# A change to a kernel

A Trainium2 kernel in raw Bass. Each change is traced through the code before it is run; then its result is given, and at the end why.

## The inputs

From the reference program:

~~~python
kernel_name = 'mk_decoder_preln_d1_seqx_r4_f9e012'
~~~

The reference program's inputs, by name, type and shape:

~~~text
x: float32 [1, 2048, 256]
ctx_1024: float32 [1, 1601, 256]
mask_BxSxS2_bf1: bool [1, 2048, 1601]
L0_attn_Wq: float32 [256, 256]
L0_attn_bq: float32 [256]
L0_attn_Wv: float32 [256, 256]
L0_attn_bv: float32 [256]
L0_attn_anomaly_matrix: float32 [256, 256]
L0_xattn_Wq: float32 [256, 256]
L0_xattn_Wkv: float32 [256, 512]
L0_xattn_Wo: float32 [256, 256]
L0_ffn_W1: float32 [4, 256, 1024]
L0_ffn_b1: float32 [4, 1024]
L0_ffn_W2: float32 [4, 1024, 256]
L0_ffn_b2: float32 [4, 256]
L0_ffn_Wg: float32 [256, 4]
L0_ffn_bg: float32 [4]
~~~

## The kernel

This version passes the check below. Parts that the changes do not touch are left out, as marked.

~~~python
from contextlib import ExitStack
import numpy as np
import concourse.bass as bass
from concourse import mybir
ALU = mybir.AluOpType
ACT = mybir.ActivationFunctionType
AX = mybir.AxisListType
F32 = mybir.dt.float32
F32R = mybir.dt.float32r
F16 = mybir.dt.float16
BF16 = mybir.dt.bfloat16
U8 = mybir.dt.uint8
I32 = mybir.dt.int32
U32 = mybir.dt.uint32
P = 128
N = 2048
D = 256
C = D // P
T = N // P
M = 1601
H = 4
HD = D // H
KB = 402
MP = 4 * KB
MC = -(-M // P)
MLAST = M - (MC - 1) * P
NB = N // 512
E = 4
DF = 1024
FC = DF // P
EPS = 1e-5
PAD_BIAS = -3.38e38
MAX_CAP = 3.0e38
MASKED = 3.4e38
REGION = N + P
SPARE = E * REGION
REC = D + 4
BLOCKS = T + E - 1
XROWS = SPARE + E * P
V_TOP = 4096.0
SELF_TOP = 16384.0
P_TOP = 16384.0
XHALF = 2 * 512
RING = 4
NOBODY = 65536.0
WE = 2 * C * DF
NG = -(-MC // 4)
XG = [range(4 * g, min(4 * g + 4, MC)) for g in range(NG)]
BANKS = {("x", 2, 2): 0, ("x", 2, 3): 1, ("xn",): 2, ("x", 3, 0): 0, ("xq",): 2, ("qs",): 2,
# ... lines 50 to 53 left out
def stage_of(use):
    if use[0] in ("s", "sum"):
        return 0
    if use[0] in ("xn", "xq", "qs") or (use[0] == "x" and (use[1] < 2 or use[1:] in ((2, 0), (2, 1)))):
        return 1
    return 2
def build(nc, io):
    with ExitStack() as ctx:
        emit(nc, io, ctx)
def emit(nc, io, ctx):
    def sb(name, shape, dt, on=None):
        return (on or ctx).enter_context(nc.sbuf_tensor(name, shape, dt))
    def sem(name):
        return ctx.enter_context(nc.semaphore(name))
    u_dram = nc.dram_tensor("u_dram", [T, P, 2 * C, P], F32, kind="Internal").ap()
    rows_dram = nc.dram_tensor("rows_dram", [XROWS, REC], F32, kind="Internal").ap()
    w1_dram = nc.dram_tensor("w1_dram", [2, T, P, 512], F32, kind="Internal").ap()
    w2_dram = nc.dram_tensor("w2_dram", [2, T, P, 512], F32, kind="Internal").ap()
    scores = ctx.enter_context(nc.psum_tensor("scores", [P, 4, 512], F32))
    flip = ctx.enter_context(nc.psum_tensor("flip", [P, 3, 512], F32))
    self_out = flip[:, 2, :]
    cross_out = ctx.enter_context(nc.psum_tensor("cross_out", [P, 512], F32))
    ident = sb("ident", [P, P], F32)
# ... lines 77 to 96 left out
    over = sb("over", [P, E, T], F32)
# ... lines 98 to 120 left out
    exp_self = sb("exp_self", [P, N], F32, keep)
    ps_self = sb("ps_self", [P, 4, 2, 512], F16, keep)
    constants_set = sem("constants_set")
    x_rows_loaded = [sem(f"x_rows_loaded{g}") for g in range(4)]
    biases_loaded = sem("biases_loaded")
    pro = ExitStack()
    w_raw = sb("w_raw", [P, 3, C, D], F32, pro)
    w_self = sb("w_self", [P, 3, 2, C, D], F32R, pro)
    x_all = sb("x_all", [P, T, D], F32, pro)
    mixed = sb("mixed", [P, 2, 2, C, D], F32R, pro)
    mixed_bias = sb("mixed_bias", [P, 2, C], F32, pro)
    bv_parts = sb("bv_parts", [1, 2, D], F32R, pro)
    one_row = sb("one_row", [1, P], F32R, pro)
    u_out = sb("u_out", [P, 4, 2 * C, P], F32R, pro)
    v_tmp = sb("v_tmp", [P, 2, D], F32, pro)
    v_bound = sb("v_bound", [P, 6], F32, pro)
    bound16 = sb("bound16", [P, 1], BF16, pro)
    stats_pro = sb("stats_pro", [P, T, 6], F32, pro)
    mv_pro = sb("mv_pro", [P, T, 2], F32, pro)
    var_eps = sb("var_eps", [P, T], F32, pro)
    rstd_pro = sb("rstd_pro", [P, T], F32, pro)
# ... lines 142 to 145 left out
    bq_col = sb("bq_col", [P, C], F32, pro)
    bv_row = sb("bv_row", [P, D], F32, pro)
    pro.close()
    keys_cross = sb("keys_cross", [P, 2, H, MP], F32R, keep)
    vals_cross = sb("vals_cross", [P, MC, H, 2, HD], F16, keep)
    pro2 = ExitStack()
    w2_raw = sb("w2_raw", [P, 4, C, D], F32, pro2)
    wk_dup = sb("wk_dup", [P, 2, C, H, 2, HD], F32R, pro2)
    wv_cross = sb("wv_cross", [P, 2, C, D], F32R, pro2)
    ctx_raw = sb("ctx_raw", [P, C, KB], F32, pro2)
    ctx_t = sb("ctx_t", [P, 2, C, MP], F32R, pro2)
    v_f32 = sb("v_f32", [P, MC, D], F32, pro2)
    v_max = sb("v_max", [P, 2, 4], F32, pro2)
    v_top = sb("v_top", [P, 2], F32, pro2)
    pro2.close()
    loop = ExitStack()
# ... lines 162 to 219 left out
    mixed_lo = sem("mixed_lo")
    bias_mixed = sem("bias_mixed")
    mixed_bias_set = sem("mixed_bias_set")
    pro_u_ready = sem("pro_u_ready")
    u_hi_ready = sem("u_hi_ready")
    u_lo_ready = sem("u_lo_ready")
    u_stored = sem("u_stored")
    pro_v_ready = sem("pro_v_ready")
    bv_hi = sem("bv_hi")
    bv_parts_set = sem("bv_parts_set")
    pro_v_hi = sem("pro_v_hi")
    bound_step = sem("bound_step")
    bound_summed = sem("bound_summed")
    bound_rooted = sem("bound_rooted")
    self_scale_step = sem("self_scale_step")
    pro_v_lo = sem("pro_v_lo")
    prologue_done = sem("prologue_done")
    cross_w_loaded = sem("cross_w_loaded")
    cross_w_hi = sem("cross_w_hi")
    cross_w_lo = sem("cross_w_lo")
    ctx_loaded = sem("ctx_loaded")
    ctx_hi = sem("ctx_hi")
    ctx_lo = sem("ctx_lo")
    cross_k_ready = sem("cross_k_ready")
    cross_k_hi = sem("cross_k_hi")
    cross_k_lo = sem("cross_k_lo")
    cross_v_ready = sem("cross_v_ready")
# ... lines 247 to 352 left out
    def bank(use):
        return BANKS[use]
    GROUPS = N // 512
    def value_chunks(n):
        return range(MC * n // (2 * H), MC * (n + 1) // (2 * H))
    block = ctx.enter_context(nc.Block())
    CONSTANTS = 15
    MIDDLE = 5
    def run_pipeline(eng, body, tiles=1):
        for j in (0, 1, 2):
            body(j, j)
        with eng.Fori(3, T - tiles, tiles) as j:
            for n in range(tiles):
                body(j + n, MIDDLE)
        for j in (T - 1, T, T + 1):
            body(j, j)
    def run_blocks(eng, body):
        for b in range(RING + 1):
            body(b, b)
        with eng.Fori(RING + 1, BLOCKS - 1 - RING, RING) as b:
            for n in range(RING):
                body(b + n, RING + 1 + n)
        for b in (BLOCKS - 2, BLOCKS - 1, BLOCKS):
            body(b, b)
    @block.sync
    def _(sp):
        x_rows = io["x"].rearrange("(t p) d -> p t d", p=P)
        sp.dma_start(x_all[:, 0:4, :], x_rows[:, 0:4, :]).then_inc(x_rows_loaded[0], 16)
        for n, w in enumerate(("WqT", "WvT", "AT")):
            sp.dma_start(w_raw[:, n, :, :], io[w].rearrange("(c p) n -> p c n", p=P)).then_inc(self_w_loaded, 16)
        for g in range(1, 4):
            sp.dma_start(x_all[:, 4 * g:4 * g + 4, :], x_rows[:, 4 * g:4 * g + 4, :]).then_inc(x_rows_loaded[g], 16)
        sp.dma_start(bq_col[:, :], io["bq"].rearrange("(c p) -> p c", p=P), allow_slow_non_contiguous=True).then_inc(biases_loaded, 16)
        sp.dma_start(bv_row[:, :], bass.AP(io["bv"].tensor, 0, [[0, P], [1, D]])).then_inc(biases_loaded, 16)
        sp.dma_start(bg_row[:, :], bass.AP(io["bg"].tensor, 0, [[0, P], [1, E]])).then_inc(biases_loaded, 16)
        sp.dma_start(wg[:, :, :], io["Wg"].rearrange("(c p) e -> p c e", p=P)).then_inc(biases_loaded, 16)
        wkv = io["Wkv"].rearrange("(c p) n -> p c n", p=P)
        sp.dma_start(w2_raw[:, 0, :, :], wkv[:, :, 0:D]).then_inc(cross_w_loaded, 16)
        sp.dma_start(w2_raw[:, 1, :, :], wkv[:, :, D:2 * D]).then_inc(cross_w_loaded, 16)
        sp.dma_start(w2_raw[:, 2, :, :], io["xWq"].rearrange("(c p) n -> p c n", p=P)).then_inc(cross_w_loaded, 16)
        sp.dma_start(w2_raw[:, 3, :, :], io["Wo"].rearrange("(c p) n -> p c n", p=P)).then_inc(cross_w_loaded, 16)
        def store_u(g):
            sp.wait_ge(u_lo_ready, C * (g + 1))
            sp.wait_ge(u_hi_ready, C * (g + 1))
            sp.dma_start(u_dram[4 * g:4 * g + 4].rearrange("t p c s -> p t c s"), u_out[:, :, :, :].bitcast(F32)).then_inc(u_stored, 16)
        ctx_v = io["ctxT"].rearrange("(c p) m -> p c m", p=P)
        for g in range(GROUPS):
            lo, hi = g * KB, min((g + 1) * KB, M)
            if g:
                sp.wait_ge(ctx_lo, g)
            sp.dma_start(ctx_raw[:, :, 0:hi - lo], ctx_v[:, :, lo:hi]).then_inc(ctx_loaded, 16)
            if g:
                store_u(g - 1)
        store_u(GROUPS - 1)
        sp.wait_ge(u_stored, 16 * GROUPS)
        sp.wait_ge(cross_w_lo, 4)
        def loads_a(t):
            sp.dma_start(u_tile[:, :, :].bitcast(F32), u_dram[bass.ds(t, 1), :, :, :].rearrange("a p c s -> p (a c) s")).then_inc(u_loaded, 16)
        def loads_x(t):
            sp.dma_start(x_tile[:, :], io["x"][bass.ds(t * P, P), :]).then_inc(x_loaded, 16)
        def loads_m(t):
            sp.dma_start(mask_tile[:, :], io["mask"][bass.ds(t * P, P), :]).then_inc(mask_loaded, 16)
        w1_pieces = io["W1"].rearrange("e (q r) (s f) -> (e q) (r s) f", q=4, s=2)
        w2_pieces = io["W2"].rearrange("e (q r p) d -> (e q) p r d", q=4, p=P)
        def load_piece(t):
            sp.dma_start(w_piece[:, 0, :].bitcast(F32), w1_pieces[bass.ds(t, 1), :, :].rearrange("a p f -> p (a f)")).then_inc(piece_loaded, 16)
            sp.dma_start(w_piece[:, 1, :].bitcast(F32).rearrange("p (r d) -> p r d", r=2),
                         w2_pieces[bass.ds(t, 1), :, :, :].rearrange("a p r d -> p (a r) d")).then_inc(piece_loaded, 16)
        def keep_piece(t):
            for part, held in ((0, w_high), (1, w_piece)):
                sp.dma_start(w1_dram[part, bass.ds(t, 1), :, :].rearrange("a p f -> p (a f)"), held[:, 0, :].bitcast(F32)).then_inc(piece_kept, 16)
                sp.dma_start(w2_dram[part, bass.ds(t, 1), :, :].rearrange("a p f -> p (a f)"), held[:, 1, :].bitcast(F32)).then_inc(piece_kept, 16)
        regions = rows_dram[0:SPARE, :].rearrange("(e b p) c -> b p e c", e=E, p=P)
        def first_pads():
            sp.dma_start(regions[0, :, :, :], pads[:, :].unsqueeze(1).broadcast_to([P, E, REC])).then_inc(pads_out, 16)
        def pad_block(t):
            sp.wait_ge(pads_out, 16 * t)
            sp.dma_start(regions[bass.ds(t, 1), :, :, :].rearrange("a p e c -> p (a e) c"),
                         pads[:, :].unsqueeze(1).broadcast_to([P, E, REC])).then_inc(pads_out, 16)
# ... lines 432 to 462 left out
        def load_w1(e):
            whole = w1s[:, e * WE:(e + 1) * WE].bitcast(F32).rearrange("p (two c f) -> p two c f", two=2, c=C)
            for part in range(2):
                sp.dma_start(whole[:, part, :, :], w1_parts[part, e, :, :, :].rearrange("c p f -> p c f")).then_inc(w1_loaded, 16)
        def load_w2(e):
            whole = w2s[:, e * WE:(e + 1) * WE].bitcast(F32).rearrange("p (two q f) -> p two q f", two=2, q=4)
            for part in range(2):
                sp.dma_start(whole[:, part, :, :], w2_parts[part, e, :, :, :].rearrange("q p f -> p q f")).then_inc(w2_loaded, 16)
# ... lines 471 to 487 left out
        def load_rows(b, k):
            if k >= 1:
                sp.wait_ge(rows_loaded, 16 * b)
            row = sp.value_load(table[0:1, 0, bass.ds(b, 1)], min_val=0, max_val=XROWS - P)
            sp.dma_start(rows[:, k % RING, :], rows_dram[bass.ds(row, P), :]).then_inc(rows_loaded, 16)
        for b in range(2):
            load_rows(b, b)
        def blocks(b, k):
            if k < BLOCKS - 2:
                if k >= 2:
                    sp.wait_ge(f_base, b - 1)
                    sp.wait_ge(f_who, b - 1)
                load_rows(b + 2, k + 2)
# ... lines 501 to 596 left out
            def norm(b, k):
                pool.wait_ge(f_eps, b + 1)
                pool.tensor_tensor(rs_f[:, 1:2], rs_f[:, 0:1], minus_half[:, 0:1], ALU.pow).then_inc(f_rstd, 1)
                if k >= RING:
                    pool.wait_ge(f_stored, 16 * (b - RING + 1))
                pool.wait_ge(rows_loaded, 16 * (b + 1))
                pool.tensor_copy(who[:, k % RING, :], rows[:, k % RING, D:D + 1]).wait_op(constants_set, CONSTANTS, "sem-ge").then_inc(f_who, 1)
# ... lines 604 to 619 left out
    def _(pe):
        def three(out, lhs, rhs, first=True, last=True):
            n = 0
            for c in range(C):
                for a, b in ((0, 0), (0, 1), (1, 0)):
                    mm = pe.matmul(out, lhs(a, c), rhs(b, c), start=(n == 0 and first), stop=(n == 3 * C - 1 and last))
                    n += 1
            return mm
        def self_u(g):
            for o in range(C):
                if g == 0:
                    pe.wait_ge(mixed_lo, 2)
                pe.wait_ge(pro_xt_lo, C * (g + 1))
                if g:
                    pe.wait_ge(u_lo_ready, C * (g - 1) + o + 1)
                three(scores[:, o, :], lambda a, c: mixed[:, 1, a, c, o * P:(o + 1) * P],
                      lambda b, c: keys_self[:, b, c, g * 512:(g + 1) * 512]).then_inc(pro_u_ready, 1)
        pe.wait_ge(constants_set, CONSTANTS)
        def flip_x_pro(g):
            for c in range(C):
                if g:
                    pe.wait_ge(rows_scaled, 4 * (g + 1))
                    pe.wait_ge(pro_xt_lo, C * (g - 1) + c + 1)
                for n in range(4):
                    if g == 0:
                        pe.wait_ge(rows_scaled, n + 1)
                    tr = pe.transpose(flip[:, c, n * P:(n + 1) * P], x_all[:, 4 * g + n, c * P:(c + 1) * P], ident[:, :])
                tr.then_inc(pro_flipped, 1)
# ... lines 648 to 652 left out
        pe.wait_ge(bound_step, 2)
        pe.matmul(scores[:, 3, 0:1], ones[:, :], bound16[:, :], start=True, stop=True).then_inc(bound_summed, 1)
        flip_x_pro(0)
        pe.wait_ge(biases_loaded, 64)
# ... lines 657 to 664 left out
                       lambda b, c: w_self[:, 0, b, c, :])
        mm.then_inc(mixed_ready, 1)
        def self_v(g):
            for n in range(4):
                if g == 0:
                    pe.wait_ge(self_w_lo, 3)
                    pe.wait_ge(bv_parts_set, 2)
                    pe.wait_ge(bound_step, 3)
                pe.wait_ge(pro_xt_lo, C * (g + 1))
                if g and n % 2 == 0:
                    pe.wait_ge(pro_v_lo, 2 * (g - 1) + n // 2 + 1)
                out = scores[:, 2 + n // 2, (n % 2) * D:(n % 2 + 1) * D]
                for part in range(2):
                    pe.matmul(out, one_row[:, :], bv_parts[:, part, :], start=(part == 0), stop=False)
                three(out, lambda a, c: keys_self[:, a, c, (4 * g + n) * P:(4 * g + n + 1) * P],
                      lambda b, c: w_self[:, 1, b, c, :], first=False).then_inc(pro_v_ready, 1)
        self_v(0)
        pe.wait_ge(mixed_lo, 1)
        for o in range(C):
            mm = three(scores[:, 0, o * D:(o + 1) * D], lambda a, c: mixed[:, 0, a, c, o * P:(o + 1) * P],
# ... lines 685 to 702 left out
        for m in range(MC):
            rows = P if m < MC - 1 else MLAST
            if m == 0:
                pe.wait_ge(cross_w_lo, 2)
            pe.wait_ge(ctx_lo, (m * P + rows - 1) // KB + 1)
            if m >= 2:
                pe.wait_ge(cross_v_copied, m - 1)
            three(flip[0:rows, m % 2, 0:D], lambda a, c: ctx_t[:, a, c, m * P:m * P + rows],
                  lambda b, c: wv_cross[:, b, c, :]).then_inc(cross_v_ready, 1)
        for g in range(4):
            for h in range(H):
                if g:
                    pe.wait_ge(cross_k_lo, H * (g - 1) + h + 1)
                elif h < 2:
                    pe.wait_ge(u_lo_ready, C * GROUPS)
                else:
                    pe.wait_ge(pro_v_lo, 2 * GROUPS)
                three(scores[:, h, 0:KB], lambda a, c: wk_dup[:, a, c, h, :, :],
                      lambda b, c: ctx_t[:, b, c, g * KB:(g + 1) * KB]).then_inc(cross_k_ready, 1)
        pe.wait_ge(cross_k_lo, 4 * H)
        def self_scores(j, k, n):
            if n == 0:
                pe.wait_ge(u_loaded, 16 * (j + 1))
            if k >= 2:
                pe.wait_ge(cross_max_half if n < 2 else cross_max_ready, 4 * (j - 1))
            elif k == 1:
                pe.wait_ge(self_exp, 1 + n // 2)
            three(scores[:, n, :], lambda a, c: u_tile[:, a * C + c, :],
                  lambda b, c: keys_self[:, b, c, n * 512:(n + 1) * 512]).then_inc(scores_ready, 1)
        def self_flip(j, k, g):
            use = ("s", g)
            if g % 2 == 0:
                pe.wait_ge(self_exp, 2 * j + g // 2 + 1)
            for n in range(4):
                m = 4 * g + n
                tr = pe.transpose(flip[:, bank(use), n * P:(n + 1) * P], exp_self[:, m * P:(m + 1) * P], ident[:, :])
            tr.then_inc(self_flipped, 1)
        def self_values(j, k, g):
            pe.wait_ge(self_p_lo, 4 * j + g + 1)
            for n in range(4):
                m = 4 * g + n
                for a, b in ((0, 0), (0, 1), (1, 0)):
                    mm = pe.matmul(self_out[:, 0:D], ps_self[:, g, a, n * P:(n + 1) * P], vals_self[:, m, b, :],
                                   start=(m == 0 and a == 0 and b == 0), stop=(m == T - 1 and a == 1))
            mm.then_inc(self_p_used, 1)
        def cross_scores(j, k, h, half):
            if h == 0 and half == 0:
                pe.wait_ge(qt_ready, j)
            if h == 0 and k < T:
                pe.wait_ge(self_exp, 2 * j + half + 1)
            if h > 0 or k >= T:
                pe.wait_ge(cross_max_ready if half else cross_max_half, 4 * (j - 1) + h)
            for n in (2 * half, 2 * half + 1):
                for part in range(2):
                    mm = pe.matmul(scores[:, n, 0:KB], qt[:, h, :], keys_cross[:, part, h, n * KB:(n + 1) * KB],
                                   start=(part == 0), stop=(part == 1))
            mm.then_inc(cross_scores_ready, 1)
        def cross_flip(j, k, h, g):
            use = ("x", h, g)
            t = j - stage_of(use)
            if g % 2 == 0:
                pe.wait_ge(cross_exp_ready, 8 * t + 2 * h + g // 2 + 1)
            for n, m in enumerate(XG[g]):
                rows = P if m < MC - 1 else MLAST
                tr = pe.transpose(flip[0:rows, bank(use), n * P:(n + 1) * P], exp_cross[:, h % 2, m * P:m * P + rows], ident[:, :])
            tr.then_inc(cross_flipped, 1)
        def cross_values(j, k, h, g):
            t = j - (2 if (h, g) in ((2, 0), (2, 1)) else stage_of(("x", h, g)))
            pe.wait_ge(cross_p_lo, 16 * t + 4 * h + g + 1)
            if h == 0 and g == 0 and k >= 2:
                pe.wait_ge(o_summed, t)
            for n, m in enumerate(XG[g]):
                rows = P if m < MC - 1 else MLAST
                pe.matmul(cross_out[:, h * P:(h + 1) * P], ps_cross[0:rows, g, 0, n * P:(n + 1) * P],
                          vals_cross[0:rows, m, h, :, :], start=(m == 0), stop=False, skip_group_check=True)
                mm = pe.matmul(cross_out[:, h * P:h * P + HD], ps_cross[0:rows, g, 1, n * P:(n + 1) * P],
                               vals_cross[0:rows, m, h, 0, :], start=False, stop=(m == MC - 1), skip_group_check=True)
            mm.then_inc(cross_p_used, 1)
        def small(use, j, k, ready, value, filled, work):
            pe.wait_ge(ready, value)
            work(flip[:, bank(use), :]).then_inc(filled, 1)
        def flip_row(src):
            def work(out):
                for c in range(C):
                    tr = pe.transpose(out[:, c * P:(c + 1) * P], src[:, c * P:(c + 1) * P], ident[:, :])
                return tr
            return work
        def flip_queries(out):
            for h in range(H):
                tr = pe.transpose(out[:, h * P:(h + 1) * P], qs[:, h, :, :].bitcast(F32), ident[:, :])
            return tr
        def gate(out):
            for c in range(C):
                mm = pe.matmul(out[:, 0:E], x3t[:, c, :], wg[:, c, :], start=(c == 0), stop=(c == C - 1))
            return mm
        def rank(out):
            pe.matmul(out[:, 0:E], below[:, :], onehot16[:, :], start=True, stop=True)
            return pe.matmul(out[:, E:2 * E], ones[:, :], onehot16[:, :], start=True, stop=True)
# ... lines 801 to 959 left out
        def warm(count):
            for n in range(count):
                pe.transpose(scores[:, 3, 0:P], ident[:, :], ident[:, :])
# ... lines 963 to 965 left out
        def flip_x(b, k):
            pe.wait_ge(f_xn, b + 1)
            for c in range(C):
                tr = pe.transpose(self_out[:, c * P:(c + 1) * P], xn_f[:, c * P:(c + 1) * P], ident[:, :])
            tr.then_inc(f_x_flipped, 1)
# ... lines 971 to 1006 left out
    def _(act):
        def copy(out, in_, **kw):
            return act.activation(out, in_, ACT.Copy, **kw)
        act.wait_ge(self_w_loaded, 16 * 3)
        copy(w_self[:, 2, 0, :, :], w_raw[:, 2, :, :]).then_inc(self_w_hi, 1)
        act.wait_ge(wq_flipped, 1)
        copy(w_self[:, 0, 0, :, :], scores[:, 0, :].rearrange("p (c n) -> p c n", c=C)).then_inc(self_w_hi, 1)
        copy(w_self[:, 1, 0, :, :], w_raw[:, 1, :, :]).then_inc(self_w_hi, 1)
        def u_hi(g):
            for o in range(C):
                act.wait_ge(pro_u_ready, C * g + o + 1)
                if g:
                    act.wait_ge(u_stored, 16 * g)
                act.wait_ge(mixed_bias_set, 2)
                act.activation(u_out[:, :, o, :], scores[:, o, :].rearrange("p (t s) -> p t s", t=4), ACT.Identity,
                               bias=mixed_bias[:, 1, o:o + 1]).then_inc(u_hi_ready, 1)
        def xt_hi_pro(g):
            for c in range(C):
                act.wait_ge(pro_flipped, C * g + c + 1)
                copy(keys_self[:, 0, c, g * 512:(g + 1) * 512], flip[:, c, :]).then_inc(pro_xt_hi, 1)
        def v_hi(g):
            for n in range(2):
                act.wait_ge(pro_v_ready, 4 * g + 2 * n + 2)
                act.wait_ge(self_scale_step, 2)
                act.activation(vals_self[:, 4 * g + 2 * n:4 * g + 2 * n + 2, 0, :],
                               scores[:, 2 + n, :].rearrange("p (m d) -> p m d", m=2), ACT.Copy,
                               scale=self_scale[:, 0:1]).then_inc(pro_v_hi, 1)
        xt_hi_pro(0)
        act.wait_ge(biases_loaded, 64)
        copy(bv_parts[:, 0, :], bv_row[0:1, :]).then_inc(bv_hi, 1)
        act.wait_ge(mixed_ready, 1)
        copy(mixed[:, 0, 0, :, :], scores[:, 1, :].rearrange("p (c n) -> p c n", c=C)).then_inc(mixed_hi, 1)
        v_hi(0)
        act.wait_ge(mixed_ready, 2)
        copy(mixed[:, 1, 0, :, :], scores[:, 0, :].rearrange("p (c n) -> p c n", c=C), scale=1.0 / 16.0).then_inc(mixed_hi, 1)
        for g in range(GROUPS):
            if g:
# ... lines 1044 to 1047 left out
            if g == 0:
                act.wait_ge(cross_w_loaded, 64)
                for dup in range(2):
                    copy(wk_dup[:, 0, :, :, dup, :], w2_raw[:, 0, :, :].rearrange("p c (h d) -> p c h d", h=H)).then_inc(cross_w_hi, 1)
                for n, w in ((1, wv_cross), (2, wq_cross), (3, wo_cross)):
                    copy(w[:, 0, :, :], w2_raw[:, n, :, :]).then_inc(cross_w_hi, 1)
            act.wait_ge(ctx_loaded, 16 * (g + 1))
            act.wait_ge(v_scale_step, 1)
            copy(ctx_t[:, 0, :, g * KB:min((g + 1) * KB, M)], ctx_raw[:, :, 0:min(KB, M - g * KB)]).then_inc(ctx_hi, 1)
        for m in range(MC):
            rows = P if m < MC - 1 else MLAST
            act.wait_ge(cross_v_ready, m + 1)
            act.wait_ge(v_pool_step, 1)
            copy(v_f32[0:rows, m, :], flip[0:rows, m % 2, 0:D]).then_inc(cross_v_copied, 1)
        act.wait_ge(u_stored, 16 * GROUPS)
        act.wait_ge(u_lo_ready, C * GROUPS)
        act.wait_ge(pro_v_lo, 2 * GROUPS)
        for g in range(4):
            for h in range(H):
                act.wait_ge(cross_k_ready, H * g + h + 1)
                copy(keys_cross[:, 0, h, g * KB:(g + 1) * KB], scores[:, h, 0:KB]).then_inc(cross_k_hi, 1)
                if g >= 2:
                    for m in value_chunks(H * (g - 2) + h):
                        act.wait_ge(v_scale_step, 4)
                        act.activation(vals_cross[:, m, :, 0, :], v_f32[:, m, :].rearrange("p (h d) -> p h d", h=H), ACT.Copy,
                                       scale=v_scale[:, 0:1]).then_inc(cross_v_hi, 1)
        copy(barrier[:, 0:1], ident[:, 0:1]).then_inc(prologue_done, 1)
        act.wait_ge(prologue_done, 3)
        def piece_high(j):
            act.wait_ge(piece_loaded, 32 * (j + 1))
            copy(w_high[:, :, :], w_piece[:, :, :].bitcast(F32)).then_inc(piece_hi, 1)
        def cross_hi(j, k, h, g):
            use = ("x", h, g)
            t = j - stage_of(use)
            act.wait_ge(cross_flipped, 16 * t + 4 * h + g + 1)
            if h + g + k > 3 + 0:
                pass
            w = len(XG[g]) * P
            rows = P if g < NG - 1 else MLAST
            if not (k == 1 and h == 0):
                act.wait_ge(cross_p_used, 16 * t + 4 * h + g - 3)
            copy(ps_cross[0:rows, g, 0, 0:w], flip[0:rows, bank(use), 0:w]).then_inc(cross_p_hi, 1)
        def self_hi(j, k, g):
            act.wait_ge(self_flipped, 4 * j + g + 1)
            if k >= 1:
                act.wait_ge(self_p_used, 4 * j + g - 3)
            copy(ps_self[:, g, 0, :], flip[:, bank(("s", g)), :], scale=P_TOP).then_inc(self_p_hi, 1)
        def body(j, k):
            a, b, c = k < T, 1 <= k <= T, k >= 2
            if c:
                cross_hi(j, k, 2, 2)
            if b:
                act.wait_ge(xn_flipped, j)
                copy(xt[:, 0, :, :], flip[:, bank(("xn",)), 0:D].rearrange("p (c s) -> p c s", c=C)).then_inc(xt_hi, 1)
            if c:
                cross_hi(j, k, 2, 3)
            if a:
                piece_high(j)
            if b:
                act.wait_ge(q_ready, j)
                if k >= 2:
                    act.wait_ge(q_flipped, j - 1)
                copy(qs[:, :, 0, :], flip[:, bank(("xq",)), 0:D].rearrange("p (h d) -> p h d", h=H)).then_inc(qs_hi, 1)
            if c:
                cross_hi(j, k, 3, 0)
# ... lines 1113 to 1166 left out
        def self_exps(j, k, half):
            if half == 0:
                act.wait_ge(self_max, j + 1)
                if k >= 1:
                    act.wait_ge(self_p_used, 4 * j)
                    act.wait_ge(x1_ready, j)
            banks = slice(half * NB // 2, (half + 1) * NB // 2)
            act.activation(exp_self[:, half * N // 2:(half + 1) * N // 2].rearrange("p (n s) -> p n s", n=NB // 2),
                           scores[:, banks, :], ACT.Exp, bias=sneg[:, 0:1],
                           accum_out=sden[:, half:half + 1]).then_inc(self_exp, 1)
        def cross_exp(j, k, h, half):
            if half == 0:
                act.wait_ge(cross_max_ready, 4 * (j - 1) + h + 1)
                if h == 0 and k >= 2:
                    act.wait_ge(o_step, 3 * (j - 1))
            cols = slice(XHALF, MP) if half else slice(0, XHALF)
            act.activation(exp_cross[:, h % 2, cols], exp_cross[:, h % 2, cols], ACT.Exp, bias=xneg[:, h % 2, 1:2],
                           scale=-1.0, accum_out=xden[:, half, h:h + 1]).then_inc(cross_exp_ready, 1)
# ... lines 1185 to 1187 left out
        def blocks(b, k):
            def x_hi_f(b):
                act.wait_ge(f_x_flipped, b + 1)
                copy(xt_f[:, 0, :, :], self_out[:, 0:D].rearrange("p (c s) -> p c s", c=C)).then_inc(f_xt_hi, 1)
            def gelu(b, n):
                act.wait_ge(f_bias, 2 * b + n + 1)
                cols = slice(n * 512, (n + 1) * 512)
                act.activation(hidden[:, cols], hidden[:, cols], ACT.Gelu).then_inc(f_gelu, 1)
            if k == 0:
                x_hi_f(0)
            if k >= 1:
                for n in range(2):
                    act.wait_ge(f_h_flipped, 2 * (b - 1) + n + 1)
                    if k >= 2:
                        act.wait_ge(f_y, b - 1)
                    copy(ht[:, 0, 4 * n:4 * n + 4, :], flip[:, n, :].rearrange("p (c s) -> p c s", c=4)).then_inc(f_ht_hi, 1)
            if k < BLOCKS:
                gelu(b, 0)
# ... lines 1206 to 1211 left out
    def _(dve):
        def low(out, full, hi):
            return dve.tensor_tensor(out, full, hi, ALU.subtract)
        def statistics_pro(g):
            tiles = range(4 * g, 4 * g + 4)
            dve.wait_ge(x_rows_loaded[g], 16)
            for t in tiles:
                dve.bn_stats(stats_pro[:, t, :], x_all[:, t, :]).then_inc(pro_stats, 1)
            dve.wait_ge(pro_stats, 8 * g + 4)
            for t in tiles:
                dve.bn_aggr(mv_pro[:, t, :], stats_pro[:, t, :]).then_inc(pro_stats, 1)
            dve.wait_ge(pro_stats, 8 * g + 8)
            dve.tensor_scalar(var_eps[:, 4 * g:4 * g + 4], mv_pro[:, 4 * g:4 * g + 4, 1], EPS, None, ALU.add).then_inc(pro_var_ready, 1)
        def scale_rows(g):
            cols = slice(4 * g, 4 * g + 4)
            dve.wait_ge(pro_powers, 2 * g + 2)
            dve.scalar_tensor_tensor(out=norms[:, cols], in0=rstd_pro[:, cols], scalar=float(D) ** 0.5, in1=std_pro[:, cols],
                                     op0=ALU.mult, op1=ALU.mult).then_inc(norm_step, 1)
            dve.wait_ge(norm_step, 4 * g + 1)
            dve.tensor_scalar(norm_eps[:, cols], norms[:, cols], 1e-9, None, ALU.add).then_inc(norm_step, 1)
            dve.wait_ge(norm_step, 4 * g + 2)
            dve.reciprocal(norm_inv[:, cols], norm_eps[:, cols]).then_inc(norm_step, 1)
            dve.wait_ge(norm_step, 4 * g + 3)
            dve.tensor_tensor(row_scale[:, cols], norm_inv[:, cols], rstd_pro[:, cols], ALU.mult).then_inc(norm_step, 1)
            dve.wait_ge(norm_step, 4 * g + 4)
            for t in range(4 * g, 4 * g + 4):
                dve.tensor_scalar(x_all[:, t, :], x_all[:, t, :], mv_pro[:, t, 0:1], row_scale[:, t:t + 1],
                                  ALU.subtract, ALU.mult).then_inc(rows_scaled, 1)
        def xt_lo_pro(g):
            for c in range(C):
                dve.wait_ge(pro_xt_hi, C * g + c + 1)
                low(keys_self[:, 1, c, g * 512:(g + 1) * 512], flip[:, c, :],
                    keys_self[:, 0, c, g * 512:(g + 1) * 512].bitcast(F32)).then_inc(pro_xt_lo, 1)
        def u_lo(g):
            for o in range(C):
                dve.wait_ge(u_hi_ready, C * g + o + 1)
                dve.scalar_tensor_tensor(out=u_out[:, :, C + o, :], in0=scores[:, o, :].rearrange("p (t s) -> p t s", t=4),
                                         scalar=mixed_bias[:, 1, o:o + 1], in1=u_out[:, :, o, :].bitcast(F32), op0=ALU.add,
                                         op1=ALU.subtract).then_inc(u_lo_ready, 1)
        dve.memset(ctx_t[:, :, :, M:MP].bitcast(F32), 0.0).then_inc(v_scale_step, 1)
        dve.memset(one_row[:, :].bitcast(F32), 1.0).then_inc(bv_parts_set, 1)
        def v_lo(g):
            for n in range(2):
                dve.wait_ge(pro_v_hi, 2 * g + n + 1)
                dve.scalar_tensor_tensor(out=vals_self[:, 4 * g + 2 * n:4 * g + 2 * n + 2, 1, :],
                                         in0=scores[:, 2 + n, :].rearrange("p (m d) -> p m d", m=2), scalar=self_scale[:, 0:1],
                                         in1=vals_self[:, 4 * g + 2 * n:4 * g + 2 * n + 2, 0, :], op0=ALU.mult,
                                         op1=ALU.subtract).then_inc(pro_v_lo, 1)
        statistics_pro(0)
        dve.wait_ge(self_w_loaded, 48)
        dve.tensor_tensor_reduce(v_tmp[:, :, :].rearrange("p c n -> p (c n)"), w_raw[:, 1, :, :].rearrange("p c n -> p (c n)"),
                                 w_raw[:, 1, :, :].rearrange("p c n -> p (c n)"), 1.0, 0.0, ALU.mult, ALU.add,
                                 v_bound[:, 0:1]).then_inc(bound_step, 1)
        dve.wait_ge(bound_step, 1)
        dve.tensor_scalar(bound16[:, :], v_bound[:, 0:1], 1.02, None, ALU.mult).then_inc(bound_step, 1)
        scale_rows(0)
        dve.wait_ge(self_w_hi, 1)
        low(w_self[:, 2, 1, :, :], w_raw[:, 2, :, :], w_self[:, 2, 0, :, :].bitcast(F32)).then_inc(self_w_lo, 1)
        dve.wait_ge(self_w_hi, 2)
        low(w_self[:, 0, 1, :, :], scores[:, 0, :].rearrange("p (c n) -> p c n", c=C),
            w_self[:, 0, 0, :, :].bitcast(F32)).then_inc(self_w_lo, 1)
        xt_lo_pro(0)
        dve.wait_ge(self_w_hi, 3)
        low(w_self[:, 1, 1, :, :], w_raw[:, 1, :, :], w_self[:, 1, 0, :, :].bitcast(F32)).then_inc(self_w_lo, 1)
        dve.wait_ge(bound_summed, 1)
        dve.tensor_copy(v_bound[:, 1:2], scores[:, 3, 0:1]).then_inc(bound_step, 1)
        dve.wait_ge(biases_loaded, 64)
        dve.wait_ge(bv_hi, 1)
        low(bv_parts[:, 1, :], bv_row[0:1, :], bv_parts[:, 0, :].bitcast(F32)).then_inc(bv_parts_set, 1)
        statistics_pro(1)
        dve.tensor_reduce(v_bound[:, 3:4], bv_row[:, :], AX.X, ALU.max, apply_absolute_value=True).then_inc(bound_step, 1)
        dve.wait_ge(mixed_hi, 1)
        low(mixed[:, 0, 1, :, :], scores[:, 1, :].rearrange("p (c n) -> p c n", c=C),
            mixed[:, 0, 0, :, :].bitcast(F32)).then_inc(mixed_lo, 1)
        dve.wait_ge(bound_step, 4)
        dve.wait_ge(bound_rooted, 1)
        dve.tensor_tensor(v_bound[:, 4:5], v_bound[:, 2:3], v_bound[:, 3:4], ALU.add).then_inc(bound_step, 1)
        dve.wait_ge(bound_step, 5)
        dve.tensor_scalar(v_bound[:, 5:6], v_bound[:, 4:5], 1e-30, 1.0 / SELF_TOP, ALU.max, ALU.mult).then_inc(bound_step, 1)
        dve.wait_ge(bound_step, 6)
        dve.reciprocal(self_scale[:, 0:1], v_bound[:, 5:6]).then_inc(self_scale_step, 1)
        dve.tensor_scalar(self_scale[:, 1:2], v_bound[:, 5:6], 1.0 / P_TOP, None, ALU.mult).then_inc(self_scale_step, 1)
        dve.wait_ge(self_scale_step, 2)
        dve.wait_ge(bias_mixed, 1)
        dve.tensor_copy(mixed_bias[:, 0, :], cross_out[:, 8:8 + C]).then_inc(mixed_bias_set, 1)
        scale_rows(1)
        v_lo(0)
        dve.wait_ge(mixed_hi, 2)
        dve.scalar_tensor_tensor(out=mixed[:, 1, 1, :, :], in0=scores[:, 0, :].rearrange("p (c n) -> p c n", c=C), scalar=1.0 / 16.0,
                                 in1=mixed[:, 1, 0, :, :].bitcast(F32), op0=ALU.mult, op1=ALU.subtract).then_inc(mixed_lo, 1)
        for g in range(GROUPS):
            if g:
# ... lines 1304 to 1306 left out
            if g == 0:
                dve.wait_ge(bias_mixed, 2)
                dve.tensor_scalar(mixed_bias[:, 1, :], cross_out[:, 16:16 + C], 1.0 / 16.0, None, ALU.mult).then_inc(mixed_bias_set, 1)
                dve.wait_ge(mixed_bias_set, 2)
            if g < GROUPS - 2:
# ... lines 1312 to 1323 left out
            if g == 2:
                for n, w in ((1, wv_cross), (2, wq_cross), (3, wo_cross)):
                    dve.wait_ge(cross_w_hi, 2 + n)
                    low(w[:, 1, :, :], w2_raw[:, n, :, :], w[:, 0, :, :].bitcast(F32)).then_inc(cross_w_lo, 1)
            dve.wait_ge(ctx_hi, g + 1)
            cols = slice(g * KB, min((g + 1) * KB, M))
            low(ctx_t[:, 1, :, cols], ctx_raw[:, :, 0:min(KB, M - g * KB)], ctx_t[:, 0, :, cols].bitcast(F32)).then_inc(ctx_lo, 1)
        dve.wait_ge(u_stored, 16 * GROUPS)
        for g in range(4):
            for h in range(H):
                if g == 0:
                    dve.wait_ge(cross_v_copied, MC)
                    dve.tensor_reduce(v_max[:, 0, h:h + 1], v_f32[:, MC * h // H:MC * (h + 1) // H, :], AX.XY, ALU.max,
                                      apply_absolute_value=True).then_inc(v_max_part, 1)
                dve.wait_ge(cross_k_hi, H * g + h + 1)
                cols = slice(g * KB, (g + 1) * KB)
                low(keys_cross[:, 1, h, cols], scores[:, h, 0:KB], keys_cross[:, 0, h, cols].bitcast(F32)).then_inc(cross_k_lo, 1)
                if g == 1 and h == H - 1:
                    dve.wait_ge(v_pool_step, 2)
                    dve.tensor_reduce(v_top[:, 0:1], v_max[:, 1, :], AX.X, ALU.max).then_inc(v_top_ready, 1)
                    dve.wait_ge(v_top_ready, 1)
                    dve.tensor_scalar(v_top[:, 1:2], v_top[:, 0:1], 1e-30, 1.0 / V_TOP, ALU.max, ALU.mult).then_inc(v_scale_step, 1)
                    dve.wait_ge(v_scale_step, 2)
                    dve.tensor_copy(v_scale[:, 1:2], v_top[:, 1:2]).then_inc(v_scale_step, 1)
# ... lines 1348 to 1355 left out
        dve.wait_ge(norm_step, 16)
        dve.tensor_scalar(norms[:, :], norms[:, :], self_scale[:, 1:2], None, ALU.mult).then_inc(norm_step, 1)
        dve.wait_ge(norm_step, 17)
        dve.wait_ge(cross_v_lo, MC)
        dve.wait_ge(cross_k_lo, 4 * H)
        dve.tensor_copy(barrier[:, 1:2], ident[:, 0:1]).then_inc(prologue_done, 2)
        dve.wait_ge(prologue_done, 3)
        def cross_lo(j, k, h, g):
            use = ("x", h, g)
            t = j - stage_of(use)
            w = len(XG[g]) * P
            rows = P if g < NG - 1 else MLAST
            dve.wait_ge(cross_p_hi, 16 * t + 4 * h + g + 1)
            low(ps_cross[0:rows, g, 1, 0:w], flip[0:rows, bank(use), 0:w], ps_cross[0:rows, g, 0, 0:w]).then_inc(cross_p_lo, 1)
        def self_lo(j, k, g):
            dve.wait_ge(self_p_hi, 4 * j + g + 1)
            dve.scalar_tensor_tensor(out=ps_self[:, g, 1, :], in0=flip[:, bank(("s", g)), :], scalar=P_TOP,
                                     in1=ps_self[:, g, 0, :], op0=ALU.mult, op1=ALU.subtract).then_inc(self_p_lo, 1)
        def part_max(j, k, n):
            dve.wait_ge(scores_ready, 4 * j + n + 1)
            dve.tensor_reduce(smax[:, n:n + 1], scores[:, n, :], AX.X, ALU.max).then_inc(max_part, 1)
        def cross_max(j, k, h, half):
            dve.wait_ge(cross_scores_ready, 8 * (j - 1) + 2 * h + half + 1)
# ... lines 1379 to 1530 left out
            def after(n):
                dve.wait_ge(gate_step, 6 * (j - 2) + n)
# ... lines 1533 to 1554 left out
        def ranks(j, k):
            dve.wait_ge(rank_ready, j - 1)
            dve.tensor_tensor(rank_e[:, :], flip[:, bank(("rank",)), 0:E], seen[:, :], ALU.add).then_inc(rank_added, 1)
            dve.wait_ge(rank_added, j - 1)
            dve.tensor_tensor(seen[:, :], flip[:, bank(("rank",)), E:2 * E], seen[:, :], ALU.add).then_inc(rank_used, 1)
        def destination(j, k):
            dve.tensor_tensor_reduce(gsc[:, 5, :], rank_e[:, :], onehot[:, :], 1.0, 0.0, ALU.mult, ALU.add,
                                     dest[:, 0:1]).then_inc(dest_step, 1)
            dve.wait_ge(dest_step, j - 1)
            if k > 2:
                dve.wait_ge(routed, 16 * (j - 2))
            dve.tensor_copy(dest_i[:, :], dest[:, :]).then_inc(dest_ready, 1)
# ... lines 1567 to 1569 left out
        def step(op):
            steps[0] += 1
            op.then_inc(table_step, 1)
            dve.wait_ge(table_step, steps[0])
# ... lines 1574 to 1608 left out
        def normalise(b, k):
            dve.wait_ge(f_rstd, b + 1)
            if k >= 1:
                dve.wait_ge(f_x_flipped, b)
            dve.tensor_scalar(xn_f[:, :], rows[:, k % RING, 0:D], mv_f[:, 0:1], rs_f[:, 1:2], ALU.subtract,
                              ALU.mult).then_inc(f_xn, 1)
        def blocks(b, k):
            def x_lo_f(b):
                dve.wait_ge(f_xt_hi, b + 1)
                low(xt_f[:, 1, :, :], self_out[:, 0:D].rearrange("p (c s) -> p c s", c=C),
                    xt_f[:, 0, :, :].bitcast(F32)).then_inc(f_xt_lo, 1)
# ... lines 1620 to 1656 left out
def kernel(**inputs):
# ... lines 1658 to 1661 left out
    def array(name):
        return _np.asarray(inputs[name])
# ... lines 1664 to 1684 left out
    for name, a in laid_out.items():
        arrays[name] = _np.ascontiguousarray(a)
        io[name] = nc.dram_tensor(name, arrays[name].shape, _mybir.dt.from_np(arrays[name].dtype), kind="ExternalInput").ap()
    io["out"] = nc.dram_tensor("out", (N, D), F32, kind="ExternalOutput").ap()
# ... lines 1689 to 1692 left out
~~~

## The check

Each version is built for the chip and then run in the instruction-level simulator with its race detector on. The run must end, and the outputs must be finite and agree with the reference within bounds. A version can fail by a data race, a semaphore race, a deadlock, NaN or inf, wrong values, a read of memory that it has not written, or a refusal by the build. The simulator fills memory that was never written with NaN and refuses most reads of bytes that still belong to an earlier tile.

## Change 1, to the kernel above

~~~diff
--- before.py
+++ after.py
@@ -129,9 +129,10 @@
     x_all = sb("x_all", [P, T, D], F32, pro)
     mixed = sb("mixed", [P, 2, 2, C, D], F32R, pro)
     mixed_bias = sb("mixed_bias", [P, 2, C], F32, pro)
-    bv_parts = sb("bv_parts", [1, 2, D], F32R, pro)
-    one_row = sb("one_row", [1, P], F32R, pro)
-    u_out = sb("u_out", [P, 4, 2 * C, P], F32R, pro)
+    bv_parts = sb("bv_parts", [2, 2, D], F32R, pro)
+    bv_mixed = sb("bv_mixed", [2, D], F32R, pro)
+    one_row = sb("one_row", [2, P], F32R, pro)
+    u_out = sb("u_out", [P, 2, 4, 2 * C, P], F32R, pro)
     v_tmp = sb("v_tmp", [P, 2, D], F32, pro)
     v_bound = sb("v_bound", [P, 6], F32, pro)
     bound16 = sb("bound16", [P, 1], BF16, pro)
@@ -152,7 +153,7 @@
     w2_raw = sb("w2_raw", [P, 4, C, D], F32, pro2)
     wk_dup = sb("wk_dup", [P, 2, C, H, 2, HD], F32R, pro2)
     wv_cross = sb("wv_cross", [P, 2, C, D], F32R, pro2)
-    ctx_raw = sb("ctx_raw", [P, C, KB], F32, pro2)
+    ctx_raw = sb("ctx_raw", [P, 3, C, KB], F32, pro2)
     ctx_t = sb("ctx_t", [P, 2, C, MP], F32R, pro2)
     v_f32 = sb("v_f32", [P, MC, D], F32, pro2)
     v_max = sb("v_max", [P, 2, 4], F32, pro2)
@@ -394,16 +395,16 @@
         def store_u(g):
             sp.wait_ge(u_lo_ready, C * (g + 1))
             sp.wait_ge(u_hi_ready, C * (g + 1))
-            sp.dma_start(u_dram[4 * g:4 * g + 4].rearrange("t p c s -> p t c s"), u_out[:, :, :, :].bitcast(F32)).then_inc(u_stored, 16)
+            sp.dma_start(u_dram[4 * g:4 * g + 4].rearrange("t p c s -> p t c s"), u_out[:, g % 2, :, :, :].bitcast(F32)).then_inc(u_stored, 16)
         ctx_v = io["ctxT"].rearrange("(c p) m -> p c m", p=P)
         for g in range(GROUPS):
             lo, hi = g * KB, min((g + 1) * KB, M)
-            if g:
-                sp.wait_ge(ctx_lo, g)
-            sp.dma_start(ctx_raw[:, :, 0:hi - lo], ctx_v[:, :, lo:hi]).then_inc(ctx_loaded, 16)
-            if g:
-                store_u(g - 1)
-        store_u(GROUPS - 1)
+            if g == 3:
+                store_u(0)
+                sp.wait_ge(ctx_lo, 1)
+            sp.dma_start(ctx_raw[:, g % 3, :, 0:hi - lo], ctx_v[:, :, lo:hi]).then_inc(ctx_loaded, 16)
+        for g in range(1, GROUPS):
+            store_u(g)
         sp.wait_ge(u_stored, 16 * GROUPS)
         sp.wait_ge(cross_w_lo, 4)
         def loads_a(t):
@@ -668,14 +669,13 @@
             for n in range(4):
                 if g == 0:
                     pe.wait_ge(self_w_lo, 3)
-                    pe.wait_ge(bv_parts_set, 2)
+                    pe.wait_ge(bv_parts_set, 4)
                     pe.wait_ge(bound_step, 3)
                 pe.wait_ge(pro_xt_lo, C * (g + 1))
                 if g and n % 2 == 0:
                     pe.wait_ge(pro_v_lo, 2 * (g - 1) + n // 2 + 1)
                 out = scores[:, 2 + n // 2, (n % 2) * D:(n % 2 + 1) * D]
-                for part in range(2):
-                    pe.matmul(out, one_row[:, :], bv_parts[:, part, :], start=(part == 0), stop=False)
+                pe.matmul(out, one_row[:, :], bv_mixed[:, :], start=True, stop=False)
                 three(out, lambda a, c: keys_self[:, a, c, (4 * g + n) * P:(4 * g + n + 1) * P],
                       lambda b, c: w_self[:, 1, b, c, :], first=False).then_inc(pro_v_ready, 1)
         self_v(0)
@@ -1015,10 +1015,10 @@
         def u_hi(g):
             for o in range(C):
                 act.wait_ge(pro_u_ready, C * g + o + 1)
-                if g:
-                    act.wait_ge(u_stored, 16 * g)
+                if g >= 2:
+                    act.wait_ge(u_stored, 16 * (g - 1))
                 act.wait_ge(mixed_bias_set, 2)
-                act.activation(u_out[:, :, o, :], scores[:, o, :].rearrange("p (t s) -> p t s", t=4), ACT.Identity,
+                act.activation(u_out[:, g % 2, :, o, :], scores[:, o, :].rearrange("p (t s) -> p t s", t=4), ACT.Identity,
                                bias=mixed_bias[:, 1, o:o + 1]).then_inc(u_hi_ready, 1)
         def xt_hi_pro(g):
             for c in range(C):
@@ -1033,7 +1033,7 @@
                                scale=self_scale[:, 0:1]).then_inc(pro_v_hi, 1)
         xt_hi_pro(0)
         act.wait_ge(biases_loaded, 64)
-        copy(bv_parts[:, 0, :], bv_row[0:1, :]).then_inc(bv_hi, 1)
+        copy(bv_parts[:, 0, :], bv_row[0:2, :]).then_inc(bv_hi, 1)
         act.wait_ge(mixed_ready, 1)
         copy(mixed[:, 0, 0, :, :], scores[:, 1, :].rearrange("p (c n) -> p c n", c=C)).then_inc(mixed_hi, 1)
         v_hi(0)
@@ -1053,7 +1053,7 @@
                     copy(w[:, 0, :, :], w2_raw[:, n, :, :]).then_inc(cross_w_hi, 1)
             act.wait_ge(ctx_loaded, 16 * (g + 1))
             act.wait_ge(v_scale_step, 1)
-            copy(ctx_t[:, 0, :, g * KB:min((g + 1) * KB, M)], ctx_raw[:, :, 0:min(KB, M - g * KB)]).then_inc(ctx_hi, 1)
+            copy(ctx_t[:, 0, :, g * KB:min((g + 1) * KB, M)], ctx_raw[:, g % 3, :, 0:min(KB, M - g * KB)]).then_inc(ctx_hi, 1)
         for m in range(MC):
             rows = P if m < MC - 1 else MLAST
             act.wait_ge(cross_v_ready, m + 1)
@@ -1245,8 +1245,8 @@
         def u_lo(g):
             for o in range(C):
                 dve.wait_ge(u_hi_ready, C * g + o + 1)
-                dve.scalar_tensor_tensor(out=u_out[:, :, C + o, :], in0=scores[:, o, :].rearrange("p (t s) -> p t s", t=4),
-                                         scalar=mixed_bias[:, 1, o:o + 1], in1=u_out[:, :, o, :].bitcast(F32), op0=ALU.add,
+                dve.scalar_tensor_tensor(out=u_out[:, g % 2, :, C + o, :], in0=scores[:, o, :].rearrange("p (t s) -> p t s", t=4),
+                                         scalar=mixed_bias[:, 1, o:o + 1], in1=u_out[:, g % 2, :, o, :].bitcast(F32), op0=ALU.add,
                                          op1=ALU.subtract).then_inc(u_lo_ready, 1)
         dve.memset(ctx_t[:, :, :, M:MP].bitcast(F32), 0.0).then_inc(v_scale_step, 1)
         dve.memset(one_row[:, :].bitcast(F32), 1.0).then_inc(bv_parts_set, 1)
@@ -1277,7 +1277,13 @@
         dve.tensor_copy(v_bound[:, 1:2], scores[:, 3, 0:1]).then_inc(bound_step, 1)
         dve.wait_ge(biases_loaded, 64)
         dve.wait_ge(bv_hi, 1)
-        low(bv_parts[:, 1, :], bv_row[0:1, :], bv_parts[:, 0, :].bitcast(F32)).then_inc(bv_parts_set, 1)
+        low(bv_parts[:, 1, :], bv_row[0:2, :], bv_parts[:, 0, :].bitcast(F32)).then_inc(bv_parts_set, 1)
+        dve.wait_ge(constants_set, CONSTANTS)
+        dve.wait_ge(bv_parts_set, 2)
+        dve.tensor_scalar(bv_parts[:, 1, :], bv_parts[:, 1, :].bitcast(F32), ident[0:2, 1:2], None, ALU.mult).then_inc(bv_parts_set, 1)
+        dve.wait_ge(bv_parts_set, 3)
+        dve.scalar_tensor_tensor(out=bv_mixed[:, :], in0=bv_parts[:, 0, :].bitcast(F32), scalar=ident[0:2, 0:1],
+                                 in1=bv_parts[:, 1, :].bitcast(F32), op0=ALU.mult, op1=ALU.add).then_inc(bv_parts_set, 1)
         statistics_pro(1)
         dve.tensor_reduce(v_bound[:, 3:4], bv_row[:, :], AX.X, ALU.max, apply_absolute_value=True).then_inc(bound_step, 1)
         dve.wait_ge(mixed_hi, 1)
@@ -1327,7 +1333,7 @@
                     low(w[:, 1, :, :], w2_raw[:, n, :, :], w[:, 0, :, :].bitcast(F32)).then_inc(cross_w_lo, 1)
             dve.wait_ge(ctx_hi, g + 1)
             cols = slice(g * KB, min((g + 1) * KB, M))
-            low(ctx_t[:, 1, :, cols], ctx_raw[:, :, 0:min(KB, M - g * KB)], ctx_t[:, 0, :, cols].bitcast(F32)).then_inc(ctx_lo, 1)
+            low(ctx_t[:, 1, :, cols], ctx_raw[:, g % 3, :, 0:min(KB, M - g * KB)], ctx_t[:, 0, :, cols].bitcast(F32)).then_inc(ctx_lo, 1)
         dve.wait_ge(u_stored, 16 * GROUPS)
         for g in range(4):
             for h in range(H):
~~~

### Trace

1. Hunks in order.
- `bv_parts`, `one_row` go to 2 partitions; new `bv_mixed` [2, D] F32R; `u_out` gains a dimension of 2. All are in `pro`.
- `ctx_raw` gains a dimension of 3, in `pro2`.
- SP: `store_u` uses slot g % 2; context loads use slot g % 3. Only g = 3 waits, after `store_u(0)`, on `ctx_lo` 1; stores 1..3 follow the loads.
- PE: one bias matmul over 2 rows; `bv_parts_set` wait 2 becomes 4.
- ACT: `u_hi` waits `u_stored` 16 * (g - 1) from g = 2; the bias copy covers 2 rows; `ctx_t` copy reads slot g % 3.
- DVE: `u_lo` slot g % 2; two new bias steps; `ctx_t` low reads slot g % 3.

2. Size of `pro`, bytes per partition, unpadded, in declaration order: `w_raw` 6144, `w_self` 12288 (18432), `x_all` 16384 (34816), `mixed` 8192 (43008), `mixed_bias` 16 (43024), `bv_parts` 2048 (45072). The rest before the change: `one_row` 512 (45584), `u_out` 8192 (53776), `v_tmp` 2048 (55824), `v_bound` 24, `bound16` 2, `stats_pro` 384, `mv_pro` 128, `var_eps` 64, `rstd_pro` 64 (56490), four omitted lines, `bq_col` 8, `bv_row` 1024. Without the omitted lines the end is 57522. After the change, `bv_mixed` adds 1024 and `u_out` adds 8192, giving at least 66738.

3. What lies over that region? `pro.close()` frees it, and the next allocations are `keys_cross` [P, 2, 4, 1608] F32R = 51456 and `vals_cross` [P, 13, 4, 2, 64] F16 = 13312. Together they take 64768 from the base of `pro`. Then `w2_raw` starts at offset 64768, if freed space is reused in stack order, as the enter/close pattern shows. Before the change, `pro` ended about 7 KB below 64768. Now it ends at least 1970 bytes above it.

4. Which buffers cross? New offsets: `one_row` ends at 46608, `u_out` at 62992, `v_tmp` at 65040, `v_bound` at 65064, `rstd_pro` at 65706, then the omitted lines, `bq_col` and `bv_row`. So the last 272 bytes of `v_tmp`, and all of `v_bound`, `bound16`, `stats_pro`, `mv_pro`, `var_eps`, `rstd_pro`, `bq_col` and `bv_row` lie above 64768. `w2_raw[:, 0]` covers 64768 to 66816, and `w2_raw[:, 1]` the next 2048. Small alignment padding only pushes the tail of `pro` further up.

5. Does anything order the two uses? SP issues `sp.dma_start(bv_row[:, :], ...)`, two further loads, and then `sp.dma_start(w2_raw[:, 0, :, :], wkv[:, :, 0:D]).then_inc(cross_w_loaded, 16)`. No `sp.wait_ge` stands between them. The Trainium skill's DMA page states that two DMAs on one queue are not ordered in their writes; only a completed semaphore wait orders them. These are two unordered writes to the same bytes.
The engines collide there too. DVE writes `stats_pro` in `statistics_pro(0)` after only `x_rows_loaded[0]`, and `v_tmp` and `v_bound` after `self_w_loaded` 48, none ordered against `cross_w_loaded`. ACT reads `bv_row[0:2, :]` after `biases_loaded` 64, which does not hold back the `w2_raw` load. This is a data race on every schedule.

6. Do `ctx_raw` and `ctx_t` hit `pro` as well? `ctx_raw` begins at 64768 + 8192 + 8192 + 4096 = 85248 and is 9648 bytes long. `ctx_t` begins at 94896. Both lie beyond 67 KB, so the early loads of slots 0, 1, 2 and the early memset do not touch `pro`.

7. Context slots: g = 3 reuses slot 0. `sp.wait_ge(ctx_lo, 1)` means DVE finished low(0), which itself waited for `ctx_hi` 1, so both readers of slot 0 are done. The data hazard is closed.

8. `ctx_loaded` counts: loads 0, 1, 2 are now in flight together on one semaphore, and ACT waits for 16 at g = 0. Can parts of loads 1 and 2 fill the 16? The skill's DMA page says yes for DMAs sharing a semaphore, since each engine posts its own increments. Previously load g waited for `ctx_lo` g, so load g - 1 had been consumed. The wait is now ambiguous: a semaphore race, later than step 5's accesses in the SP stream.

9. `u_stored`: `u_hi(1)` no longer waits, so `u_lo_ready` can reach 4 while store 0 is in flight, and store 1 can be issued after load 3. `u_hi(2)` waits for 16, which pieces of both stores may fill. This is the same kind of ambiguity.

10. Deadlock? `store_u(0)` needs `u_hi_ready` 2 and `u_lo_ready` 2. Group 0 of those has no dependence on load 3, and `ctx_lo` 1 needs only load 0. `u_hi(2)` needs store 0, which comes before load 3; `u_hi(3)` needs 32, from store 1, which needs group 1 only. Load 3's consumers come later. No cycle shows in the printed lines; parts of the ACT and DVE group loops are left out.

11. Bias values: `ident[0:2, 1:2]` is (0, 1) and `ident[0:2, 0:1]` is (1, 0), assuming `ident` is the identity. Row 0 of `bv_mixed` is the high part and row 1 the low part; ones times both rows sum to the bias. `bv_row` is loaded on all partitions, so rows 0:2 exist. `bv_parts_set` goes 1 (memset), 2, 3, 4, matching the PE wait of 4. The waits for 2 and 3 order each DVE write before its reader. All operands start at partition 0, so the legality and quadrant questions close.

12. Space: `pro2` grows by 6432 bytes to about 69.2 KB, over 64768 plus `exp_self`, `ps_self` and persistent buffers. The omitted allocations keep the total from being formed, so a build refusal remains a side risk.

13. Forecast weight: the overlap of the `pro` tail with `w2_raw` needs only stack reuse, and SP issues its colliding writes before any context load. It ranks above the shared-semaphore faults of steps 8 and 9, which come later. The expected first failure is a data race on the SBUF bytes shared by `w2_raw` and `bv_row` or the statistics buffers.

Verdict before the run: it fails with a data race (chance of passing: 4 in 100).

### Result

The version failed with a data race.

~~~text
RaceCondition: Single-core race (core 0)
WRITE(w2_raw) without proper synchronization with prior op WRITE(bq_col) that updates biases_loaded to 16, but this WRITE only waited on biases_loaded >= 0. Both are SDMA packets (numbered per (queue, engine) ring, over the whole run, in the order their producers registered them): prior is packets on HWDGE queue of SP (qSPDynamicHW) engines 0,1,2,3,4,5,6,7,8,9,10,11,12,13,14,15 (#7 on engine 0); current is packets on HWDGE queue of SP (qSPDynamicHW) engines 0,1,2,3,4,5,6,7,8,9,10,11,12,13,14,15 (#11 on engine 0): same ring (engine 0), but no packet from #7 up to (not including) #11 carries DMB [cut]
Prior Instruction I-59 :  SP DMACopy out=[dt.float32@bq_col_set:[[2, 128], [1, 2], [1, 1]]] in=[dt.float32@bq_set:[[1, 128], [128, 2], [1, 1]]] queue=qSPDynamicHW mode=Copy oob_is_err=True cce_op=AluOpType.bypass single_packet=False ant_dge_precooked=True  update:S[biases_loaded]+=16
Current Instruction I-63 :  SP DMACopy out=[dt.float32@w2_raw_set:[[2048, 128], [256, 2], [1, 256]]] in=[dt.float32@Wkv_set:[[512, 128], [65536, 2], [1, 256]]] queue=qSPDynamicHW mode=Copy oob_is_err=True cce_op=AluOpType.bypass single_packet=False ant_dge_precooked=True  update:S[cross_w_loaded]+=16
~~~

## Trying a fix

Step 5 found this fault: WRITE(w2_raw), I-63, lands on bytes of `bq_col`, I-59, unordered, because the enlarged `pro` passes offset 64768. Aliasing `v_tmp` and `bv_mixed` recovers 3072 bytes. Steps 8 and 9 name two shared counts, `ctx_loaded` and `u_stored`, mended as well.

~~~diff
--- before.py
+++ after.py
@@ -131,8 +131,8 @@
     mixed_bias = sb("mixed_bias", [P, 2, C], F32, pro)
     bv_parts = sb("bv_parts", [2, 2, D], F32R, pro)
-    bv_mixed = sb("bv_mixed", [2, D], F32R, pro)
+    bv_mixed = bv_parts[:, 0, :]
     one_row = sb("one_row", [2, P], F32R, pro)
     u_out = sb("u_out", [P, 2, 4, 2 * C, P], F32R, pro)
-    v_tmp = sb("v_tmp", [P, 2, D], F32, pro)
+    v_tmp = u_out[:, 1, 0, :, :].bitcast(F32).rearrange("p (a b) s -> p a (b s)", a=2)
     v_bound = sb("v_bound", [P, 6], F32, pro)
     bound16 = sb("bound16", [P, 1], BF16, pro)
@@ -394,4 +394,6 @@
         sp.dma_start(w2_raw[:, 3, :, :], io["Wo"].rearrange("(c p) n -> p c n", p=P)).then_inc(cross_w_loaded, 16)
         def store_u(g):
+            if g:
+                sp.wait_ge(u_stored, 16 * g)
             sp.wait_ge(u_lo_ready, C * (g + 1))
             sp.wait_ge(u_hi_ready, C * (g + 1))
@@ -403,4 +405,6 @@
                 store_u(0)
                 sp.wait_ge(ctx_lo, 1)
+            if g:
+                sp.wait_ge(ctx_loaded, 16 * g)
             sp.dma_start(ctx_raw[:, g % 3, :, 0:hi - lo], ctx_v[:, :, lo:hi]).then_inc(ctx_loaded, 16)
         for g in range(1, GROUPS):
~~~

Removing 3072 bytes brings the counted end of `pro` from 66738 to 63666, leaving 1102 for padding and the omitted lines. The scratch in slot 1 of `u_out` is finished before `mixed_bias_set` reaches 2, and the in-place bias step reads and writes matching elements. The SP waits order each increment after the earlier ones. The main risk is that `pro2`, 6432 bytes larger, now lies under a loop tile that SP loads early, or another use in omitted lines. Chance of passing: 72 in 100.

The patched version passed the check.

The run confirms that the patched version ends with no race reported and correct values; it was not run on a chip. The patch cures the overlap by shrinking `pro`, and keeps the two `u_out` slots and three `ctx_raw` slots. The added waits on `ctx_loaded` and `u_stored` give up having several context loads, or two stores, in flight at once. No run tested those waits alone, so they are not proven necessary.

## Why change 1 failed

The Trainium skill's DMA page states the deciding rule: DMAs on one queue are not ordered in their writes without a wait on the first one's completion semaphore. Before the change no wait protected these lines, only the gap between the end of `pro` and offset 64768.

A chip would likely be harmed (not run): the Wkv load can also overwrite `bv_row`, which ACT reads after only `biases_loaded` 64, and DVE writes statistics into other bytes that this load writes.

The trace in hindsight. Steps 2 to 5 decided it, and their sums recount correctly. The last step singled out `bv_row` or the statistics buffers; the reported pair involves `bq_col`, which step 4 lists.

Step 3 rested on an assumed stack reuse, which the message bears out. Steps 2 and 10 leaned on left-out lines. The build-refusal doubt of step 12 is settled for the failing version, since the run reached the race detector.

The shared-semaphore faults of steps 8 and 9 were reported by no run. The patched version adds waits that close both, so its pass neither confirms nor clears the two forecasts.

To carry over. When a buffer grows in a region that is closed and reallocated for loads issued early without a wait, add up both layouts in bytes and check that no buffer of the old region shares bytes with an early-written buffer of the new one, or that a wait orders the two uses.
